# A change to a kernel

A Trainium2 kernel in raw Bass. Each change is traced through the code before it is run; then its result is given, and at the end why.

## The inputs

From the reference program:

~~~python
kernel_name = 'mk_prb_d2_jaxref_r8_0fd839'
~~~

The reference program's inputs, by name, type and shape:

~~~text
L0_attn_x: float32 [8, 512, 128]
L0_attn_W_qkv: float32 [128, 384]
L0_attn_W_proj: float32 [128, 128]
L0_attn_b_proj: float32 [128]
L0_attn_lambda_q1: float32 [4]
L0_attn_lambda_k1: float32 [4]
L0_attn_lambda_q2: float32 [4]
L0_attn_lambda_k2: float32 [4]
L0_attn_subln_w: float32 [8]
L0_ffn_weight: float32 [128, 128]
L0_ffn_bias: float32 [128]
L1_attn_w_qkv: float32 [128, 384]
L1_attn_w_proj: float32 [128, 128]
L1_ffn_k0: bool [256, 512]
L1_ffn_k1: bool [512, 512]
L1_ffn_k2: bool [512, 128]
L1_ffn_s0: float32 []
L1_ffn_s1: float32 []
L1_ffn_s2: float32 []
~~~

## The kernel

This version passes the check below. Parts that the changes do not touch are left out, as marked.

~~~python
from contextlib import ExitStack
import numpy as np
import concourse.bass as bass
from concourse import mybir
ALU = mybir.AluOpType
ACT = mybir.ActivationFunctionType
AX = mybir.AxisListType
F32 = mybir.dt.float32
F32R = mybir.dt.float32r
BF16 = mybir.dt.bfloat16
I32 = mybir.dt.int32
U8 = mybir.dt.uint8
P = 128
NSEQ, N, D = 8, 512, 128
T = N // P
H, HD = 16, 8
STEPS = 16
PARTS = 2
RING = 4
DQK = (4, 8)
MAPS = (2, 1)
ROWS = tuple(PARTS * PARTS * d for d in DQK)
THIRDS = 3
THIRD_ROWS = 8 * DQK[0]
Q_PLACES = ((0, slice(0, 3)), (1, slice(3, 6)), (2, slice(6, 7)))
K_PLACES = ((0, slice(0, 7, 3)), (1, slice(1, 5, 3)), (2, slice(2, 6, 3)))
LAST_PLACE, LAST_PART = 7, (2, 1)
TILES = 4
TILE_ROWS = 32
HEADS = (2 * H, H)
SCALE = (4 ** -0.5, 8 ** -0.5)
BOUND = (60.0, 84.0)
NORM_LIMIT = tuple(b * b * (1 - 2.0 ** -6) for b in BOUND)
VW = HD + 1
VHEAD = 2 * VW
VROW = (H - 1) * VHEAD + 32 + 2
FF = 512
NF = FF // P
BLOCK = 32
FP6_MAX = 7.5
SCALE_EPS = 1e-30
EPS = 1e-5
FLT_MAX = float(np.finfo(np.float32).max)
SQUARE_CLAMP = 2e19
LAMBDA_INIT = 0.8 - 0.6 * float(np.exp(-0.3 * 12))
RSQRT_SEED = float(0x5F3759DF)
NEWTON = 3
RSQRT_OPS = 2 + 3 * NEWTON
RSQRT_HALF = 2 + 3
WARM = 60
WARM_AGAIN = 16
ORDER = ([("A", 0), ("B", 0), ("A", 1), ("B", 1), ("C", 0)] + [(kind, b - (kind == "C")) for b in range(2, 6) for kind in "ABC"]
         + [("A", 6), ("B", 6), ("A", 7), ("B", 7), ("C", 5), ("C", 6), ("C", 7)])
UNITS = len(ORDER)
INDEX = {unit: u for u, unit in enumerate(ORDER)}
TAKER = dict(x_t0="dve", x_t1="dve", q0="dve", k0="dve", v0="dve", q1="dve", k1="dve", v1="dve",
             qk_norm1="dve", w_t="dve", quant_mm="dve",
             project0="dve", project1="dve", ff0="act", ff1="act", ff1_b="act", ff2="act", ff2_b="act", ff_t="dve",
             fast="dve")
PE_ONLY = ("ff1", "ff2")
PROLOGUE = [*(("norm0", 0, part) for part in range(5)), ("fast_cols", 0), ("x_t0", 0), ("bound0", 0),
            ("fast", 0, "q", 0), ("fast", 0, "q", 1), ("fast", 0, "k", 0), ("q0", 0), ("k0", 0), ("exact0", 0)]
FAST = (("q", 0), ("q", 1), ("k", 0), ("k", 1))
IN_BRANCH = (*(("fast", 0, *f) for f in FAST[:3]), ("q0", 0), ("k0", 0))
OWN_BANK = {("fast", 0, "q", 0): 4, ("fast", 0, "q", 1): 2, ("fast", 0, "k", 0): 5, ("q0", 0): None}
FIRST = [
    {0: [("v0", 0)], 1: [("fast", 0, "k", 1)], 3: [("setup", 0)], 5: [("quant", 0, 0), ("quant", 0, 1)],
     6: [("quant", 0, 2), ("quant", 0, 3), ("quant", 0, 4), ("quant", 0, 5)], 9: [("take", 0, "A", 0)],
     10: [("quant", 0, 6), ("quant_w", 0), ("norm0", 1, 0)], 12: [("norm0", 1, 1)], 13: [("w_t", 0), ("norm0", 1, 2)],
     14: [("quant_mm", 0), ("norm0", 1, 3)],
     15: [("norm0", 1, 4), ("x_t0", 1), ("regroup", 0, "A", 0), ("take", 0, "A", 1), ("regroup", 0, "A", 1)]},
    {0: [("lambda", 0)], 1: [("bias", 0), ("q0", 1)], 3: [("quant", 1, 0)], 4: [("quant", 1, 1), ("quant", 1, 2)], 5: [("k0", 1)],
     6: [("quant", 1, 3)], 7: [("quant", 1, 4), ("v0", 1)], 9: [("exact0", 1), ("take", 0, "B", 0)],
     10: [("regroup", 0, "B", 0), ("quant", 1, 5)], 11: [("quant", 1, 6)], 12: [("bias", 1)],
     13: [("quant_mm", 1), ("norm0", 2, 0), ("norm0", 2, 1)], 14: [("norm0", 2, 2), ("norm0", 2, 3)], 15: [("take", 0, "B", 1)]},
    {1: [("norm0", 2, 4), ("regroup", 0, "B", 1)], 2: [("x_t0", 2), ("combine", 0, 0), ("combine", 0, 1)],
     3: [("q0", 2), ("combine", 0, 2), ("combine", 0, 3), ("combine", 0, 4)], 4: [("k0", 2)], 5: [("combine", 0, 5)],
     6: [("out_t0", 0)], 7: [("exact0", 2)], 8: [("project0", 0), ("norm1", 0, 0)],
     9: [("take", 1, "A", 0), ("norm1", 0, 1), ("norm1", 0, 2), ("norm1", 0, 3)], 11: [("norm1", 0, 4), ("regroup", 1, "A", 0)],
     12: [("x_t1", 0)], 13: [("q1", 0)], 14: [("rope", 0, "q", 0), ("ff0", 0, 0)], 15: [("rope", 0, "q", 1), ("k1", 0)]},
    {0: [("take", 1, "A", 1), ("rope", 0, "k", 0)], 2: [("rope", 0, "k", 1), ("ff0", 0, 1)], 3: [("qk_norm1", 0)], 4: [("v1", 0)],
     5: [("exact1", 0), ("ff0", 0, 2)], 6: [("ff0", 0, 3)], 8: [("ff1", 0, 0)], 9: [("regroup", 1, "A", 1), ("take", 1, "B", 0)],
     10: [("regroup", 1, "B", 0)], 11: [("ff1_b", 0, 0)], 13: [("quant", 2, 0), ("quant", 2, 1), ("quant", 2, 2)],
     14: [("quant", 2, 3), ("quant", 2, 4), ("ff1", 0, 1)], 15: [("quant", 2, 5), ("quant", 2, 6)]},
    {0: [("ff1_b", 0, 1)], 1: [("ff1", 0, 2), ("take", 1, "B", 1), ("ff1_b", 0, 2)], 2: [("regroup", 1, "B", 1)],
     3: [("bias", 2), ("combine", 1, 0), ("combine", 1, 1), ("combine", 1, 2)], 4: [("quant_mm", 2)], 5: [("combine", 1, 3)],
     6: [("ff1", 0, 3), ("combine", 1, 4), ("ff1_b", 0, 3), ("combine", 1, 5), ("out_t0", 1)], 9: [("take", 0, "C", 0), ("v0", 2)],
     10: [("regroup", 0, "C", 0), ("project0", 1), ("norm1", 1, 0)], 11: [("norm1", 1, 1), ("norm1", 1, 2), ("norm1", 1, 3)],
     12: [("norm1", 1, 4), ("ff2", 0), ("ff2_b", 0)], 14: [("x_t1", 1)], 15: [("ff_t", 0)]},
]
LOOP = [
    {0: [("ff0", -1, 0)], 1: [("take", -2, "C", 1), ("ff0", -1, 1)], 2: [("regroup", -2, "C", 1), ("q1", -1)],
     4: [("rope", -1, "q", 0), ("rope", -1, "q", 1), ("ff0", -1, 2)], 5: [("out_t1", -2), ("k1", -1)],
     7: [("rope", -1, "k", 0), ("rope", -1, "k", 1), ("v1", -1)], 9: [("take", 0, "A", 0), ("qk_norm1", -1)], 10: [("ff0", -1, 3)],
     11: [("regroup", 0, "A", 0), ("project1", -2)], 12: [("exact1", -1)], 13: [("ff1", -1, 0), ("ff1_b", -1, 0), ("norm0", 1, 0)],
     14: [("ff1", -1, 1), ("norm0", 1, 1)], 15: [("ff1_b", -1, 1), ("norm0", 1, 2)]},
    {0: [("ff1", -1, 2), ("norm0", 1, 3)], 1: [("take", 0, "A", 1), ("norm0", 1, 4), ("ff1_b", -1, 2)],
     2: [("regroup", 0, "A", 1), ("x_t0", 1)], 3: [("quant", 1, 0)], 4: [("q0", 1)],
     5: [("quant", 1, 1), ("quant", 1, 2), ("quant", 1, 3)], 6: [("ff1", -1, 3), ("quant", 1, 4)], 7: [("ff1_b", -1, 3)],
     9: [("take", 0, "B", 0), ("k0", 1), ("quant", 1, 5)], 10: [("quant", 1, 6)], 11: [("regroup", 0, "B", 0)],
     12: [("bias", 1), ("quant_mm", 1)], 14: [("exact0", 1), ("ff2", -1)]},
    {1: [("take", 0, "B", 1), ("ff2_b", -1)], 2: [("regroup", 0, "B", 1)], 3: [("combine", 0, 0)], 4: [("v0", 1), ("combine", 0, 1)],
     5: [("combine", 0, 2), ("combine", 0, 3)], 6: [("ff_t", -1)], 7: [("combine", 0, 4)], 8: [("combine", 0, 5), ("out_t0", 0)],
     9: [("take", -1, "C", 0), ("regroup", -1, "C", 0), ("project0", 0), ("norm1", 0, 0)], 11: [("norm1", 0, 1), ("norm1", 0, 2)],
     13: [("norm1", 0, 3), ("norm1", 0, 4)], 14: [("x_t1", 0)]},
]
LAST = [
    {0: [("ff0", 5, 0)], 1: [("take", 4, "C", 1), ("ff0", 5, 1)],
     2: [("regroup", 4, "C", 1), ("q1", 5), ("rope", 5, "q", 0), ("rope", 5, "q", 1)], 3: [("out_t1", 4)], 4: [("ff0", 5, 2)],
     5: [("k1", 5)], 7: [("rope", 5, "k", 0), ("project1", 4)], 8: [("rope", 5, "k", 1), ("take", 6, "A", 0)], 9: [("ff0", 5, 3)],
     10: [("v1", 5)], 11: [("qk_norm1", 5)], 12: [("regroup", 6, "A", 0)],
     13: [("exact1", 5), ("ff1", 5, 0), ("ff1_b", 5, 0), ("norm0", 7, 0)], 14: [("norm0", 7, 1), ("ff1", 5, 1), ("norm0", 7, 2)],
     15: [("ff1_b", 5, 1)]},
    {0: [("ff1", 5, 2), ("norm0", 7, 3)], 1: [("take", 6, "A", 1), ("norm0", 7, 4), ("ff1_b", 5, 2)],
     2: [("regroup", 6, "A", 1), ("x_t0", 7), ("quant", 7, 0)], 3: [("quant", 7, 1)],
     4: [("q0", 7), ("quant", 7, 2), ("quant", 7, 3), ("quant", 7, 4), ("quant", 7, 5)], 6: [("ff1", 5, 3)],
     7: [("ff1_b", 5, 3), ("k0", 7)], 8: [("bias", 7)], 10: [("quant", 7, 6)], 11: [("take", 6, "B", 0), ("regroup", 6, "B", 0)],
     12: [("exact0", 7), ("v0", 7)], 14: [("ff2", 5)]},
    {0: [("ff2_b", 5)], 1: [("take", 6, "B", 1)], 2: [("regroup", 6, "B", 1), ("v_move", 5), ("combine", 6, 0)],
     3: [("combine", 6, 1), ("combine", 6, 2), ("ff_t", 5)], 4: [("combine", 6, 3)],
     5: [("combine", 6, 4), ("quant_mm", 7), ("combine", 6, 5)], 6: [("out_t0", 6)], 7: [("project0", 6), ("norm1", 6, 0)],
     9: [("take", 7, "A", 0)], 10: [("norm1", 6, 1), ("norm1", 6, 2), ("norm1", 6, 3)], 11: [("norm1", 6, 4)],
     12: [("regroup", 7, "A", 0), ("x_t1", 6)], 13: [("q1", 6)], 14: [("rope", 6, "q", 0), ("rope", 6, "q", 1), ("ff0", 6, 0)],
     15: [("k1", 6)]},
    {0: [("take", 7, "A", 1), ("regroup", 7, "A", 1)], 1: [("v1", 6)], 2: [("rope", 6, "k", 0), ("rope", 6, "k", 1), ("ff0", 6, 1)],
     4: [("qk_norm1", 6)], 5: [("ff0", 6, 2)], 6: [("exact1", 6), ("ff0", 6, 3)], 8: [("ff1", 6, 0)],
     9: [("take", 7, "B", 0), ("ff1_b", 6, 0)], 10: [("regroup", 7, "B", 0), ("ff1", 6, 1)], 12: [("ff1_b", 6, 1)],
     13: [("ff1", 6, 2)], 14: [("ff1_b", 6, 2)], 15: [("ff1", 6, 3), ("ff1_b", 6, 3)]},
    {1: [("take", 7, "B", 1), ("regroup", 7, "B", 1), ("ff2", 6), ("ff2_b", 6)],
     2: [("v_move", 6), ("combine", 7, 0), ("combine", 7, 1)], 3: [("combine", 7, 2), ("combine", 7, 3)],
     4: [("combine", 7, 4), ("combine", 7, 5), ("ff_t", 6)], 5: [("out_t0", 7)], 6: [("project0", 7), ("norm1", 7, 0)],
     7: [("norm1", 7, 1)], 8: [("norm1", 7, 2)], 9: [("take", 5, "C", 0)],
     10: [("norm1", 7, 3), ("norm1", 7, 4), ("regroup", 5, "C", 0)], 11: [("x_t1", 7)], 12: [("q1", 7)],
     13: [("rope", 7, "q", 0), ("rope", 7, "q", 1), ("ff0", 7, 0)], 14: [("k1", 7), ("rope", 7, "k", 0)]},
    {1: [("take", 5, "C", 1), ("v1", 7)], 2: [("rope", 7, "k", 1), ("regroup", 5, "C", 1)], 3: [("qk_norm1", 7)], 4: [("out_t1", 5)],
     5: [("project1", 5)], 6: [("ff0", 7, 1)], 7: [("ff0", 7, 2)], 8: [("exact1", 7), ("take", 6, "C", 0)], 9: [("ff0", 7, 3)],
     10: [("regroup", 6, "C", 0)], 11: [("ff1", 7, 0), ("ff1_b", 7, 0)], 14: [("ff1", 7, 1), ("ff1_b", 7, 1)]},
    {1: [("take", 6, "C", 1)], 2: [("regroup", 6, "C", 1)], 3: [("out_t1", 6), ("project1", 6)], 6: [("ff1", 7, 2), ("ff1_b", 7, 2)],
     7: [("ff1", 7, 3), ("ff1_b", 7, 3)], 9: [("ff2", 7), ("take", 7, "C", 0)], 10: [("regroup", 7, "C", 0)], 12: [("ff2_b", 7)],
     15: [("ff_t", 7)]},
]
EPILOGUE = [("take", 7, "C", 1), ("regroup", 7, "C", 1), ("out_t1", 7), ("project1", 7)]
def of_body(table, b):
    return {s: [(name, b + off, *args) for name, off, *args in items] for s, items in table.items()}
TABLE = [*FIRST, *(of_body(table, b) for b in range(2, 6) for table in LOOP), *LAST]
LAST_JOB = EPILOGUE[-1]
def is_job(item):
    return item[0] in TAKER and item[0] not in PE_ONLY
class Plan:
    def __init__(self):
        self.made, self.taken, self.before = {}, {}, {}
        n, last = dict(dve=0, act=0), None
        for item in [*PROLOGUE, *(item for table in TABLE for s in range(STEPS) for item in table.get(s, [])), *EPILOGUE]:
            own_bank = item in OWN_BANK
            if item[0] in TAKER or item[0] in ("exact0", "exact1"):
                self.before[item] = None if own_bank else last
            if is_job(item):
# ... lines 158 to 162 left out
PLAN = Plan()
# ... lines 164 to 177 left out
    def pairs(self, s):
        return [(2 * (self.first_step + s) + half) % 3 for half in range(2)]
    def slot(self, s):
        return (self.first_step + s) % 3
def values_free(layer, b):
    U = Unit(INDEX["C" if layer else "A", b])
    earlier = [u for u in range(U.u) if Unit(u).v == U.v]
    return STEPS * (earlier[-1] + 1) if earlier else 0
def rows(ap, n):
    return ap.unsqueeze(len(ap.shape)).broadcast_to(list(ap.shape) + [n])
def two_layers(nc, x_in, w_qkv0, w_proj0, b_proj0, lq1, lk1, lq2, lk2, subln, w_ffn0, b_ffn0,
               w_qkv1, w_proj1, k0, k1, k2, s0, s1, s2, rope, out):
    with ExitStack() as ctx:
        def sb(name, shape, dt):
            return ctx.enter_context(nc.sbuf_tensor(name, shape, dt))
        def sem(name):
            return ctx.enter_context(nc.semaphore(name))
        ps_s = ctx.enter_context(nc.psum_tensor("ps_s", [P, 6, N], F32))
        ps_pv = ctx.enter_context(nc.psum_tensor("ps_pv", [P, N], F32))
        ps_misc = ctx.enter_context(nc.psum_tensor("ps_misc", [P, N], F32))
# ... lines 198 to 250 left out
        q_blk = sb("q_blk", [P, 3, N // BLOCK], F32)
        fast = sb("fast", [P, 38], F32)
        fast_low, fast_sign, fast_ones = fast[:, 32:34], fast[:, 34:36], fast[:, 36:38]
        fast_w, fast_hi = tmp[:, 2, :], h0_lo
        recip = sb("recip", [P, N // BLOCK, 2], F32)
# ... lines 256 to 264 left out
        parts_dram = nc.dram_tensor("parts_dram", [1 + NSEQ, 2, 4 * P, N], F32, kind="Internal").ap()
        thirds_dram = nc.dram_tensor("thirds_dram", [NSEQ - 1, 2, 8 * P, N], BF16, kind="Internal").ap()
# ... lines 267 to 272 left out
        fast_rounded = sem("fast_rounded")
# ... lines 274 to 311 left out
        job_made = sem("job_made")
# ... lines 313 to 318 left out
        qk_loaded = dict(A0=sem("qk_loaded_a0"), B0=sem("qk_loaded_b0"), A=sem("qk_loaded_a"), B=sem("qk_loaded_b"),
                         C=sem("qk_loaded_c"), D=sem("qk_loaded_d"))
# ... lines 321 to 332 left out
        LN_OPS = 7 + RSQRT_OPS
        SPLIT_OPS = 2
        ROPE_OPS = 3
        QUANT_OPS, QUANT_W_OPS = 15, 13
        QUANT_AT = (0, 4, 5, 7, 9, 11, 13, 15)
        COMBINE_OPS = 7 + RSQRT_OPS
        SHIFT_OPS, SHIFT_ADDED = (3, 1, 1), 3
        BOUND_OPS, BOUND0_OPS = 8, 5
        GEN_HEADS = (HEADS[0], HEADS[1], HEADS[0])
        GEN_MADE = tuple(n * T + 1 for n in GEN_HEADS)
        GEN_USES = (HEADS[0] * T + 1, HEADS[1] * T + 8, HEADS[0] * T + 14)
        W_DMAS, FF_DMAS = 20, 5
        SETUP_OPS = 23
        FAST_OPS = 6
        K_ONES = 16 * 2 * TILES
        FIRST_WRITTEN = 16 * PARTS
        LOADED = 16 * 2 * TILES
        SHIFTED = 16 * PARTS
        THIRD_OPS = 2
        THIRDS_WRITTEN = 16 * MAPS[0] * (THIRDS + 1)
        def loaded(U):
            return LOADED * (U.times + 1) - (16 * TILES if U.u == 0 else 0)
        def general(layer, b):
            return (1, b) if layer == 1 else (0, 0) if b == 0 else (2, b - 1)
        TAKEN = dict(dve=job_taken, act=job_taken_act)
        def wait(eng, s, value):
            if value > 0:
                eng.wait_ge(s, value)
        def wait_taken(eng, item):
            e, n = PLAN.taken[item]
            eng.wait_ge(TAKEN[e], n)
        def own_instruction(eng):
            eng.sem_inc(waits_passed, 1)
        def operands(U):
            q, k = (q_c, k_c) if U.layer == 1 or U.first else (q_ab, k_ab)
            return q, k, (4 if U.stack in ("A0", "B", "D") else 0), 4
        def flag_of(layer, b):
            p = 1 + b if layer == 1 else 0
            return flags[0:1, p:p + 1]
        def bank_of(item):
            if item in OWN_BANK:
                return ps_pv[:] if OWN_BANK[item] is None else ps_s[:, OWN_BANK[item], :]
            return ps_misc[:]
        def parts_of(layer, b, i):
            return parts_dram[1 + b if layer == 1 else 0, i].rearrange("(s a p) n -> s a p n", s=MAPS[layer], a=PARTS * PARTS)
        def thirds_of(b, i):
            return thirds_dram[b - 1, i].rearrange("(s a p) n -> s a p n", s=MAPS[0], a=8)
# ... lines 380 to 392 left out
        def write_last(eng, b):
            eng.wait_ge(shift_ops[1], SHIFT_OPS[1] * (b + 1))
            own_instruction(eng)
            for i in range(2):
                eng.dma_start(parts_of(1, b, i)[0, 3], qk_parts[:, i, 1].bitcast(F32)).then_inc(parts_written[i], 16)
        def write_thirds(eng, b, i):
            times = 2 * (b - 1) + i + 1
            eng.wait_ge(thirds_made, THIRD_OPS * times)
            eng.wait_ge(rest_split, THIRD_OPS * times)
            own_instruction(eng)
            n = P // MAPS[0]
            for m in range(MAPS[0]):
                r = slice(n * m, n * (m + 1))
                for a, at in (Q_PLACES, K_PLACES)[i]:
                    dst = thirds_of(b, i)[m, at].rearrange("a p n -> p a n")
                    eng.dma_start(dst, qk_thirds[r, i, a].unsqueeze(1).broadcast_to([n, dst.shape[1], N])).then_inc(thirds_written[i], 16)
        def write_last_third(eng, b):
            eng.wait_ge(shift_ops[2], SHIFT_OPS[2] * b)
            own_instruction(eng)
            n = P // MAPS[0]
            for i in range(2):
                for m in range(MAPS[0]):
                    r = slice(n * m, n * (m + 1))
                    eng.dma_start(thirds_of(b, i)[m, LAST_PLACE], qk_thirds[r, i, LAST_PART[i]]).then_inc(thirds_written[i], 16)
        def parts_done(times):
            return 16 * (PARTS + 1) * times
# ... lines 419 to 443 left out
        def clear_shift(eng, U, first):
            slot, n = operands(U)[2:]
            for i in range(PARTS):
                eng.dma_start(q_c[ROWS[0] + i::TILE_ROWS, slot + first:slot + n].bitcast(F32),
                              shifts[0:TILES * (n - first), i, :].bitcast(F32)).then_inc(shift_cleared[U.stack], 16)
        def spread_shift(eng, kind):
            h0 = H if kind == "B" else 0
            for i in range(PARTS):
                eng.dma_start(beside[kind][ROWS[0] + i::TILE_ROWS].bitcast(F32),
                              shifts[h0:h0 + H, i, :].bitcast(F32)).then_inc(shift_spread, 16)
        def unit(kind, b):
            return Unit(INDEX[kind, b])
        def x_of(b):
            return x_ring[:, b % RING]
        waiting_values = x_ring[:, 4 % RING]
        def own_values(place):
            return v_aug[:, place, :, 0:H * VHEAD].rearrange("p t (h e) -> p t h e", h=H)[:, :, :, VW:VW + HD]
# ... lines 461 to 467 left out
            def load_qk(U):
                load(sp, U, 0)
                load(sp, U, 1)
            def scores_done(U):
                sp.wait_ge(scores_made, 2 * U.first_step)
            def writes(layer, b):
                for i in range(2):
                    if layer == 0:
                        write_thirds(sp, b, i)
                    else:
                        write(sp, 1, b, i, [0], parts_written[i])
            def load_weights():
                sp.dma_start(w1_raw, w_qkv1[:, 0:2 * D]).then_inc(w_loaded, 16)
                sp.dma_start(w1_v[:], w_qkv1[:, 2 * D:3 * D]).then_inc(w_loaded, 16)
                sp.dma_start(wf_raw, w_ffn0).then_inc(w_loaded, 16)
                sp.dma_start(bias[:, 0, :], b_proj0.partition_broadcast(P)).then_inc(w_loaded, 16)
                sp.dma_start(bias[:, 1, :], b_ffn0.partition_broadcast(P)).then_inc(w_loaded, 16)
                for i, v in enumerate((lq1, lk1, lq2, lk2)):
                    sp.dma_start(lam_in[:, i, :], v.partition_broadcast(P)).then_inc(w_loaded, 16)
                for w, w_proj in ((wp0, w_proj0), (wp1, w_proj1)):
                    by_row = w_proj.rearrange("(a j e) d -> j a e d", j=4, e=HD)
                    for j in range(4):
                        sp.dma_start(w[32 * j:32 * j + 32, :], by_row[j]).then_inc(w_loaded, 16)
            def load_factors():
                for i, v in enumerate((s0, s1, s2)):
                    sp.dma_start(s_bc[:, i:i + 1], v.partition_broadcast(P)).then_inc(w_loaded, 16)
# ... lines 494 to 554 left out
        def _(pool):
# ... lines 556 to 568 left out
            nc.gpsimd.tensor_tensor(quant[:, 0:2 * D], w0_qk[:].rearrange("p i d -> p (i d)"), w0_qk[:].rearrange("p i d -> p (i d)"),
                                    ALU.mult).then_inc(w0_squared, 1)
            pool.dma_start(k0_u8, k0.rearrange("(a p) f -> p a f", p=P)).then_inc(ff_loaded, 16)
            pool.dma_start(k1_u8, k1.rearrange("(a p) f -> p a f", p=P)).then_inc(ff_loaded, 16)
            pool.dma_start(k2_u8, k2.rearrange("(a p) f -> p a f", p=P)).then_inc(ff_loaded, 16)
# ... lines 574 to 578 left out
            def load_x(b, loaded):
                pool.dma_start(x_of(b), x_dram[b].rearrange("p (t d) -> p t d", t=T)).then_inc(loaded, 16)
# ... lines 581 to 584 left out
            def split_xn(b):
                wait_taken(pool, ("x_t1", b))
                own_instruction(pool)
                nc.gpsimd.tensor_copy(xn_hi, xn_ts[1][:]).then_inc(xn_split, 1)
                pool.wait_ge(xn_split, 2 * b + 1)
                nc.gpsimd.tensor_tensor(xn_lo, xn_ts[1][:], xn_hi.bitcast(F32), ALU.subtract).then_inc(xn_split, 1)
            def split_rest(b, i):
                times = 2 * (b - 1) + i
                pool.wait_ge(thirds_made, THIRD_OPS * (times + 1))
                nc.gpsimd.tensor_copy(qk_thirds[:, i, 1], qk_rest[:]).then_inc(rest_split, 1)
                pool.wait_ge(rest_split, THIRD_OPS * times + 1)
                nc.gpsimd.tensor_tensor(qk_thirds[:, i, 2], qk_rest[:], qk_thirds[:, i, 1], ALU.subtract).then_inc(rest_split, 1)
            def store(b):
                if b == NSEQ - 1:
                    return
                wait_taken(pool, ("project1", b))
                own_instruction(pool)
                pool.dma_start(out[b].rearrange("(p t) d -> p t d", t=T), x_of(b)).then_inc(stored, 16)
            def load_next(b):
                if RING <= b < NSEQ:
                    pool.wait_ge(stored, 16 * (b - RING + 1))
                    load_x(b, x_loaded)
            def move_values(b):
                wait_taken(pool, ("v1", b))
                pool.wait_ge(pv_made, values_free(1, b))
                nc.gpsimd.tensor_copy(own_values(unit("C", b).v), waiting_values.rearrange("p t (h e) -> p t h e", h=H)).then_inc(v_moved, 1)
            def run(items):
                for name, b, *_ in items:
                    if name in ("q0", "k0") and b > 0:
                        split_rest(b, "qk".index(name[0]))
                    elif name == "v_move":
                        move_values(b)
                    elif name == "x_t1":
                        split_xn(b)
                        load_next(b + 2)
                    elif name == "project1":
                        store(b)
# ... lines 622 to 627 left out
        def _(act):
            def job(item):
                if not is_job(item) or PLAN.taken[item][0] != "act":
                    return
                name, b = item[:2]
                act.wait_ge(job_made, PLAN.made[item])
                if name in ("ff0", "ff1_b"):
                    wait(act, ff_split, 2 * (2 * NF * b + (0 if name == "ff0" else NF) + item[2]))
                    nc.scalar.activation(ff_out[:], ps_misc[:], ACT.Relu).then_inc(job_taken_act, 1)
                elif name == "ff2_b":
                    nc.scalar.mul(ff_out[:], ps_misc[:], small[:, 14:15]).then_inc(job_taken_act, 1)
# ... lines 639 to 645 left out
            def fast_weights(n):
                i, slot = "qk".index(FAST[n][0]), FAST[n][1]
                dst = fast_w[:, n * P:(n + 1) * P].rearrange("p (g r) -> p g r", g=TILES)[:, :, 0:ROWS[0]].rearrange("p g (a d) -> p g a d", d=DQK[0])
                src = w0_raw[:, i * D + slot * H:i * D + (slot + 1) * H].rearrange("p (g d) -> p g d", g=TILES)
                nc.scalar.copy(dst, src.unsqueeze(2).broadcast_to([P, TILES, PARTS * PARTS, DQK[0]])).then_inc(fast_w_made, 1)
# ... lines 651 to 660 left out
            act.wait_ge(fast_ops, FAST_OPS)
            for n, f in enumerate(FAST[:3]):
                act.wait_ge(job_made, PLAN.made["fast", 0, *f])
                i = "qk".index(f[0])
                nc.scalar.activation(fast_hi[:, n, :], bank_of(("fast", 0, *f)), ACT.Identity, bias=fast_ones[:, i:i + 1],
                                     scale=fast_sign[:, i:i + 1]).then_inc(fast_rounded, 1)
            for i, name in enumerate(("q0", "k0")):
                act.wait_ge(job_made, PLAN.made[name, 0])
                nc.scalar.copy(qk_parts[:, i, 0, :], bank_of((name, 0))).then_inc(first_hi, 1)
            for u in range(UNITS):
                U = Unit(u)
                for s in range(STEPS):
                    S = U.first_step + s
# ... lines 674 to 687 left out
        def _(pe):
            def transposes(dst, src):
                for t in range(T):
                    ins = nc.tensor.transpose(dst[:, t * P:(t + 1) * P], src(t), ident[:])
                return ins
            def in_columns(ps, w, x):
                for j in range(4):
                    c = slice(32 * j, 32 * j + 32)
                    ins = nc.tensor.matmul(ps[c, :], w[:, c], x, start=True, stop=True)
                return ins
            def products(ps, w, hi, lo, start, stop):
                nc.tensor.matmul(ps, w, hi, start=start, stop=False)
                return nc.tensor.matmul(ps, w, lo, start=False, stop=stop)
            def job(item):
                name, b, *args = item
                ps = bank_of(item)
                def after(*earlier):
                    wait_taken(pe, earlier)
# ... lines 706 to 714 left out
                elif name in ("x_t0", "x_t1"):
# ... lines 716 to 719 left out
                    else:
                        ins = transposes(ps, lambda t: xn[:, t, :])
                elif name == "fast":
                    after("x_t0", b)
                    pe.wait_ge(first_half, 1)
                    n = FAST.index(tuple(args))
                    pe.wait_ge(fast_w_made, n + 1)
                    ins = in_columns(ps, fast_w[:, n * P:(n + 1) * P], xn_t[:])
                elif name in ("q0", "k0", "q1", "k1"):
                    after("x_t" + name[1], b)
                    if item == ("q0", 0):
                        pe.wait_ge(w0_made, 4)
                    w = (w0_qk if layer == 0 else w1_qk)[:, 0 if name[0] == "q" else 1, :]
# ... lines 733 to 774 left out
            def heads_within(layer, b):
                if layer == 0:
                    pe.wait_ge(bound0_ops, BOUND0_OPS)
                else:
                    pe.wait_ge(bound_ops, BOUND_OPS * (b + 1))
                own_instruction(pe)
                return pe.value_load(flag_of(layer, b))
            def exact_max(layer, b, holds):
                ps = ps_misc[:]
                way, times = general(layer, b)
                n = GEN_HEADS[way]
                parts = THIRDS if way == 2 else PARTS
                qm, k = ((h0_hi, qk_parts), (h1_hi, qk_parts), (q_masked, qk_thirds))[way]
                with pe.If(holds != 32):
                    e, taken = PLAN.before[f"exact{layer}", b]
                    pe.wait_ge(TAKEN[e], taken)
                    base = GEN_USES[way] * times + 1
                    own_instruction(pe)
                    with pe.Fori(0, n) as j:
                        pe.wait_ge(gen_masked[way], n * times + j + 1)
                        for t in range(T):
                            pe.wait_ge(gen_taken[way], base + T * j + t)
                            for a in range(parts):
                                for c in range(parts):
                                    ins = nc.tensor.matmul(ps, qm[:, a, t * P:(t + 1) * P], k[:, 1, c, :],
                                                           start=a + c == 0, stop=a + c == 2 * parts - 2)
                            ins.then_inc(gen_made[way], 1)
                    pe.wait_ge(gen_taken[way], base + T * n + (0, 1, 1)[way])
                    transposes(ps, lambda t: row_wide[:, t] if way == 2 else row_max[:, t * 2 * H:t * 2 * H + P]).then_inc(gen_made[way], 1)
                    pe.wait_ge(gen_taken[way], base + GEN_USES[way])
                    if way == 0:
                        pe.wait_ge(shift_added, SHIFT_ADDED)
                with pe.Else():
                    pe.sem_inc(gen_made[way], GEN_MADE[way])
            def scores(U, s):
                S = U.first_step + s
                g, c = s // 4, s % 4
                q, k, slot0, _ = operands(U)
                n = U.rows
                wait(pe, exps_made, 2 * S - 1)
                for j in range(4):
                    h = 4 * g + j
                    row, slot = TILE_ROWS * (h % TILES), slot0 + h // TILES
                    bank = 2 * U.pairs(s)[j // 2] + j % 2
                    ins = nc.tensor.matmul(ps_s[:, bank, :], k[row:row + n, slot, c * P:(c + 1) * P], q[row:row + n, slot, :],
                                           start=True, stop=True)
                    if j % 2 == 1:
                        ins.then_inc(scores_made, 1)
            def pv(U, s):
                S = U.first_step + s
                g, c = s // 4, s % 4
                odd = g % 2
                pe.wait_ge(exps_made, 2 * S + 2)
                if s % 8 == 0:
                    wait(pe, pv_taken, 2 * U.u + s // 8)
                if s == 0:
                    wait_taken(pe, (f"v{U.layer}", U.b))
                    if U.layer == 1 and U.b in (5, 6):
                        pe.wait_ge(v_moved, U.b - 4)
                for j in range(4):
                    a = (4 * g + j) * VHEAD + (0 if odd else VW)
                    ins = nc.tensor.matmul(ps_pv[32 * j:32 * j + 32, :], v_aug[:, U.v, c, a:a + 32], probs[:, U.slot(s), j, :],
                                           start=c == 0 and not odd, stop=c == 3 and odd == 1)
                ins.then_inc(pv_made, 1)
            def run(items, holds=None):
                for item in items:
                    if item[0] in TAKER:
                        job(item)
                    elif item[0] in ("exact0", "exact1"):
                        exact_max(int(item[0][-1]), item[1], holds)
                    elif item[0] == "bound0":
                        pe.wait_ge(ones_made, 1)
                        pe.wait_ge(w0_squared, 1)
                        nc.tensor.matmul(ps_s[0:32, 3, 0:2 * D], ff_out[:, 0:32], quant[:, 0:2 * D], start=True, stop=True).then_inc(w0_summed, 1)
            def warm(n):
                for _ in range(n):
                    nc.tensor.transpose(ps_s[:, 0, 0:P], ident[:], ident[:])
            pe.wait_ge(pool_made, 2)
            warm(WARM)
            run(PROLOGUE[:-1])
            exact_max(0, 0, heads_within(0, 0))
            for u in range(UNITS):
                U = Unit(u)
                for s in range(STEPS):
                    if u == 0:
                        if s == 0:
                            warm(WARM_AGAIN)
                            wait_taken(pe, ("fast", 0, "k", 0))
                        elif s == 4:
                            wait_taken(pe, ("fast", 0, "k", 1))
                        elif s == 8:
                            pe.wait_ge(qk_loaded["A0"], loaded(U))
                            pe.wait_ge(first_k_loaded, 16 * TILES)
                            pe.wait_ge(k_ones_loaded, K_ONES)
                            pe.wait_ge(shift_cleared["A0"], SHIFTED)
                    elif s == 0:
                        pe.wait_ge(qk_loaded[U.stack], loaded(U))
                        if U.first:
                            pe.wait_ge(shift_cleared[U.stack], SHIFTED)
                    scores(U, s)
                    items = TABLE[u].get(s, [])
                    exact = items and items[0][0] in ("exact0", "exact1")
                    holds = heads_within(int(items[0][0][-1]), items[0][1]) if exact else None
                    if s >= 2:
                        pv(U, s - 2)
                    elif u > 0:
                        pv(Unit(u - 1), STEPS - 2 + s)
                    run(items, holds)
            for s in range(STEPS - 2, STEPS):
                pv(Unit(UNITS - 1), s)
            run(EPILOGUE)
        @block.vector
        def _(dve):
            last = []
            def settled():
                if last:
                    dve.wait_ge(*last)
            def rsqrt(v, y, a, b, yi, s, base, n, half):
                if half == 0:
                    dve.wait_ge(s, base + n)
                    nc.vector.tensor_scalar(yi, v.bitcast(I32), 1, None, ALU.logical_shift_right).then_inc(s, 1)
                    dve.wait_ge(s, base + n + 1)
                    nc.vector.tensor_scalar(y.bitcast(I32), yi, -1.0, RSQRT_SEED, ALU.mult, ALU.add).then_inc(s, 1)
                n += 2 if half == 0 else RSQRT_HALF
                for _ in range(1 if half == 0 else NEWTON - 1):
                    dve.wait_ge(s, base + n)
                    nc.vector.tensor_tensor(a, y, y, ALU.mult).then_inc(s, 1)
                    dve.wait_ge(s, base + n + 1)
                    nc.vector.scalar_tensor_tensor(b, a, -0.5, v, ALU.mult, ALU.mult).then_inc(s, 1)
                    dve.wait_ge(s, base + n + 2)
                    nc.vector.scalar_tensor_tensor(y, b, 1.5, y, ALU.add, ALU.mult).then_inc(s, 1)
                    n += 3
                return n
            def layer_norm(layer, b, part):
                ops, base = norm_ops[layer], b * LN_OPS
                xc = tmp[:, 0, :].rearrange("p (t d) -> p t d", t=T)
                sq = tmp[:, 1, :].rearrange("p (t d) -> p t d", t=T)
                st = [stat[:, i, 0:T] for i in range(6)]
                settled()
                if part == 0:
                    x = x_of(b)
                    if (layer, b) == (0, 1):
                        dve.wait_ge(x1_loaded, 16)
                    elif layer == 0 and b > 1:
                        dve.wait_ge(x_loaded, 16 * (max(b, RING - 1) - 1))
                    own_instruction(dve)
                    nc.vector.tensor_reduce(st[0], x, AX.X, ALU.add).then_inc(ops, 1)
                    dve.wait_ge(ops, base + 1)
                    nc.vector.tensor_scalar(st[1], st[0], 1.0 / D, None, ALU.mult).then_inc(ops, 1)
                    dve.wait_ge(ops, base + 2)
                    nc.vector.tensor_tensor(xc, x, rows(st[1], D), ALU.subtract).then_inc(ops, 1)
                    n = 3
                elif part == 1:
                    nc.vector.tensor_tensor(sq, xc, xc, ALU.mult).then_inc(ops, 1)
                    dve.wait_ge(ops, base + 4)
                    nc.vector.tensor_reduce(st[0], sq, AX.X, ALU.add).then_inc(ops, 1)
                    dve.wait_ge(ops, base + 5)
                    nc.vector.tensor_scalar(st[2], st[0], 1.0 / D, EPS, ALU.mult, ALU.add).then_inc(ops, 1)
                    n = 6
                elif part in (2, 3):
                    n = rsqrt(st[2], st[3], st[4], st[5], stat_i[:, 0:T], ops, base, 6, part - 2)
                else:
                    nc.vector.tensor_tensor(xn[:], xc, rows(st[3], D), ALU.mult).then_inc(ops, 1)
                    n = LN_OPS
                last[:] = ops, base + n
            def quantise(b, part):
                ops, base, F = (quant_ops, b * QUANT_OPS, N) if b is not None else (quant_w_ops, 0, D)
                nb = F // BLOCK
                amax, sc, r = (q_blk[:, i, 0:nb] for i in range(3))
                xs, p2, t = (tmp[:, i, 0:F] for i in range(3))
                x = quant[:] if b is not None else wf_raw
                blk = lambda a: a.rearrange("p (b e) -> p b e", e=BLOCK)
                done = [QUANT_AT[part] if b is not None else 0]
                settled()
                def step(ins):
                    ins.then_inc(ops, 1)
                    done[0] += 1
                    last[:] = ops, base + done[0]
                    dve.wait_ge(*last)
# ... lines 954 to 1013 left out
            def square(b, i):
                hi = qk_parts[:, i, 0, :].bitcast(F32)
                nc.vector.tensor_tensor(qk_sq[:, i, :], hi, hi, ALU.mult).then_inc(bound_ops, 1)
                last[:] = bound_ops, BOUND_OPS * b + i + 1
            finished = [0]
            def parts_free(b, i):
                if b == 0:
                    dve.wait_ge(first_written[i], FIRST_WRITTEN)
                    dve.wait_ge(second_written[i], FIRST_WRITTEN)
                else:
                    dve.wait_ge(parts_written[i], parts_done(b))
# ... lines 1025 to 1041 left out
            def split_ff(name, b, f):
                hi, lo = ((h0_hi, h0_lo) if name == "ff0" else (h1_hi, h1_lo))
                hi, lo = hi[:, f, :], lo[:, f, :]
                n = 2 * (2 * NF * b + (0 if name == "ff0" else NF) + f)
                wait_taken(dve, (name, b, f))
                settled()
                nc.vector.tensor_copy(hi, ff_out[:]).then_inc(ff_split, 1)
                dve.wait_ge(ff_split, n + 1)
                nc.vector.tensor_tensor(lo, ff_out[:], hi.bitcast(F32), ALU.subtract).then_inc(ff_split, 1)
                last[:] = ff_split, n + 2
            def job(item):
# ... lines 1053 to 1073 left out
                def taken(ins):
                    ins.then_inc(job_taken, 1)
                    last[:] = job_taken, n
# ... lines 1077 to 1080 left out
                elif name in ("x_t0", "x_t1"):
                    if item == ("x_t1", 0):
                        dve.wait_ge(shift_spread, 2 * SHIFTED)
                    taken(nc.vector.tensor_copy(xn_ts[layer][:], ps))
                elif name == "fast":
                    n, i = FAST.index(tuple(args)), "qk".index(args[0])
                    nc.vector.tensor_scalar(fast_hi[:, n, :], ps, fast_sign[:, i:i + 1], fast_ones[:, i:i + 1], ALU.mult,
                                            ALU.add).then_inc(fast_rounded, 1)
                    taken(fast_operand(n))
                elif name in ("q0", "k0", "q1", "k1"):
                    i = 0 if name[0] == "q" else 1
                    if layer == 0:
# ... lines 1093 to 1139 left out
            def fast_operand(n):
                i, slot = "qk".index(FAST[n][0]), FAST[n][1]
                dve.wait_ge(fast_rounded, n + 1)
                return nc.vector.scalar_tensor_tensor((q_c, k_c)[i][:, 4 + slot, :], bank_of(("fast", 0, *FAST[n])), fast_low[:, i:i + 1],
                                                      fast_hi[:, n, :].bitcast(F32), ALU.mult, ALU.add)
            def first_parts():
                for n in range(3):
                    fast_operand(n).then_inc(job_taken, 1)
                for i, name in enumerate(("q0", "k0")):
                    ps, (hi, lo) = bank_of((name, 0)), (qk_parts[:, i, a, :] for a in range(PARTS))
                    dve.wait_ge(job_made, PLAN.made[name, 0])
                    dve.wait_ge(first_hi, i + 1)
                    nc.vector.tensor_tensor(lo, ps, hi.bitcast(F32), ALU.subtract).then_inc(split_ops[0], SPLIT_OPS)
                    dve.wait_ge(split_ops[0], (i + 1) * SPLIT_OPS)
                    dve.sem_inc(job_taken, 1)
            def fast_columns():
                settled()
                nc.vector.tensor_reduce(fast[:, 0:32], ident[:].rearrange("p (g r) -> p r g", g=TILES), AX.X, ALU.add).then_inc(fast_ops, 1)
                dve.wait_ge(fast_ops, 1)
                nc.vector.tensor_reduce(fast_low[:, 0:1], fast[:, 8:16], AX.X, ALU.add).then_inc(fast_ops, 1)
                nc.vector.tensor_reduce(fast_low[:, 1:2], fast[:, 4:12], AX.X, ALU.add).then_inc(fast_ops, 1)
                nc.vector.memset(fast_ones[:, 0:1], 0.0).then_inc(fast_ops, 1)
                nc.vector.tensor_reduce(fast_ones[:, 1:2], fast[:, 16:18], AX.X, ALU.add).then_inc(fast_ops, 1)
                dve.wait_ge(fast_ops, 5)
                nc.vector.tensor_scalar(fast_sign, fast_low, -2.0, 1.0, ALU.mult, ALU.add).then_inc(fast_ops, 1)
                last[:] = fast_ops, FAST_OPS
# ... lines 1166 to 1179 left out
            def exact_first():
# ... lines 1181 to 1183 left out
                with dve.If(bound0_holds[0] != 32):
# ... lines 1185 to 1202 left out
                    for kind in "AB":
                        U = unit(kind, 0)
# ... lines 1205 to 1230 left out
                    def step(ins):
                        nonlocal done
                        ins.then_inc(gen_taken[2], 1)
                        done += 1
                        dve.wait_ge(gen_taken[2], done)
# ... lines 1236 to 1280 left out
                    def step(ins):
                        nonlocal done
                        ins.then_inc(gen_taken[1], 1)
                        done += 1
                        dve.wait_ge(gen_taken[1], done)
# ... lines 1286 to 1325 left out
            def add_bias(b):
                settled()
                two = bias[:, 0, :].unsqueeze(1).broadcast_to([P, T, D])
                nc.vector.tensor_tensor(x_of(b), x_of(b), two, ALU.add).then_inc(bias_added, 1)
                last[:] = bias_added, b + 1
            def take_pair(b, kind, pr):
                u = INDEX[kind, b]
                dve.wait_ge(pv_made, STEPS * u + 8 * (pr + 1))
                settled()
                nc.vector.transpose(pv_sb[:], ps_pv[:]).then_inc(pv_taken, 1)
                last[:] = pv_taken, 2 * u + pr + 1
            def regroup(b, kind, pr):
                G = 2 * INDEX[kind, b] + pr
                v = pv_sb[:].rearrange("p (c r) -> p c r", r=BLOCK)[:, :, 0:2 * VW].rearrange("p c (o e) -> p c o e", o=2)
                dst = heads[:, 0 if kind == "A" else 1].rearrange("p t d -> p (t d)")
                dst = dst.rearrange("p (c a o e) -> p a c o e", a=2, o=2, e=HD)[:, pr]
                settled()
                nc.vector.reciprocal(recip[:], v[:, :, :, HD]).then_inc(recip_ops, 1)
                dve.wait_ge(recip_ops, G + 1)
                nc.vector.tensor_tensor(dst, v[:, :, :, 0:HD], rows(recip[:], HD), ALU.mult).then_inc(regroup_ops, 1)
                last[:] = regroup_ops, G + 1
            def turn_out(layer, b):
                settled()
                src = quant[:] if layer == 0 else heads[:, 1].rearrange("p t d -> p (t d)")
                nc.vector.transpose(out_t[:], src).then_inc(out_made[layer], 1)
                last[:] = out_made[layer], b + 1
            done = [0]
            def setup(ins):
                ins.then_inc(setup_ops, 1)
                done[0] += 1
                last[:] = setup_ops, done[0]
            def setup_first():
                dve.wait_ge(pool_made, 2)
                for m in range(2):
                    setup(nc.vector.tensor_reduce(head_mask[:, m * H:(m + 1) * H].rearrange("p (g l) -> p g l", g=TILES),
                                                  ident[:].rearrange("p (s d g l) -> p s g l d", s=2, l=4, g=TILES)[:, m], AX.X, ALU.add))
                setup(nc.vector.tensor_reduce(head_mask[:, 32:48], ident[:].rearrange("p (d h) -> p h d", h=H), AX.X, ALU.add))
                settled()
                for m in range(2):
                    setup(nc.vector.tensor_copy(head_sel[:, m * H:(m + 1) * H], head_mask[:, 32:48]))
# ... lines 1366 to 1399 left out
            def setup_lambda():
                settled()
                dve.wait_ge(lam_exped, 1)
                setup(nc.vector.tensor_tensor(small[:, 6:7], small[:, 5:6], small[:, 4:5], ALU.subtract))
                settled()
                setup(nc.vector.tensor_scalar(small[:, 8:9], small[:, 6:7], LAMBDA_INIT, None, ALU.subtract))
                assert done[0] == SETUP_OPS, done[0]
            def run(items):
                for item in items:
# ... lines 1409 to 1417 left out
                    elif name == "combine":
                        combine(b, *args)
                    elif name in ("exact0", "exact1"):
                        (exact_max0 if name == "exact0" else exact_max1)(b)
                    elif name == "rope":
                        rope(b, *args)
# ... lines 1424 to 1450 left out
def rope_table():
    inv_freq = (1.0 / np.float32(10000.0) ** (np.arange(0, HD, 2, dtype=np.float32) / np.float32(HD))).astype(np.float32)
    token = (np.arange(P)[None, :] * T + np.arange(T)[:, None]).reshape(-1).astype(np.float32)
    angle = (token[None, :] * inv_freq[:, None]).astype(np.float32).astype(np.float64)
    table = np.stack([np.cos(angle), np.sin(angle)]).astype(np.float32)
    table = np.repeat(table, 2 * H, axis=1)
    even = np.arange(P) // H % 2 == 0
    table[1, even] = -table[1, even]
    return np.ascontiguousarray(table)
_INS = ['L0_attn_x', 'L0_attn_W_qkv', 'L0_attn_W_proj', 'L0_attn_b_proj', 'L0_attn_lambda_q1', 'L0_attn_lambda_k1',
        'L0_attn_lambda_q2', 'L0_attn_lambda_k2', 'L0_attn_subln_w', 'L0_ffn_weight', 'L0_ffn_bias', 'L1_attn_w_qkv',
        'L1_attn_w_proj', 'L1_ffn_k0', 'L1_ffn_k1', 'L1_ffn_k2', 'L1_ffn_s0', 'L1_ffn_s1', 'L1_ffn_s2', 'rope']
def kernel(**inputs):
# ... lines 1464 to 1468 left out
    given['L0_attn_subln_w'] = _np.tile(_np.asarray(given['L0_attn_subln_w']), H).reshape(P, 1)
# ... lines 1470 to 1473 left out
    for name in _INS:
        a = _np.ascontiguousarray(given[name])
        arrays[f"in_{name}_dram"] = a
        args.append(nc.dram_tensor(f"in_{name}_dram", a.shape, _mybir.dt.from_np(a.dtype), kind="ExternalInput").ap())
    out = nc.dram_tensor("out_0_dram", (NSEQ, N, D), _mybir.dt.float32, kind="ExternalOutput").ap()
# ... lines 1479 to 1482 left out
~~~

## The check

Each version is built for the chip and then run in the instruction-level simulator with its race detector on. The run must end, and the outputs must be finite and agree with the reference within bounds. A version can fail by a data race, a semaphore race, a deadlock, NaN or inf, wrong values, a read of memory that it has not written, or a refusal by the build. The simulator fills memory that was never written with NaN and refuses most reads of bytes that still belong to an earlier tile.

## Change 1, to the kernel above

~~~diff
--- before.py
+++ after.py
@@ -48,7 +48,6 @@
 RSQRT_OPS = 2 + 3 * NEWTON
 RSQRT_HALF = 2 + 3
 WARM = 60
-WARM_AGAIN = 16
 ORDER = ([("A", 0), ("B", 0), ("A", 1), ("B", 1), ("C", 0)] + [(kind, b - (kind == "C")) for b in range(2, 6) for kind in "ABC"]
          + [("A", 6), ("B", 6), ("A", 7), ("B", 7), ("C", 5), ("C", 6), ("C", 7)])
 UNITS = len(ORDER)
@@ -59,10 +58,10 @@
              fast="dve")
 PE_ONLY = ("ff1", "ff2")
 PROLOGUE = [*(("norm0", 0, part) for part in range(5)), ("fast_cols", 0), ("x_t0", 0), ("bound0", 0),
-            ("fast", 0, "q", 0), ("fast", 0, "q", 1), ("fast", 0, "k", 0), ("q0", 0), ("k0", 0), ("exact0", 0)]
-FAST = (("q", 0), ("q", 1), ("k", 0), ("k", 1))
+            ("fast", 0, "q", 0), ("fast", 0, "k", 0), ("fast", 0, "q", 1), ("q0", 0), ("k0", 0), ("exact0", 0)]
+FAST = (("q", 0), ("k", 0), ("q", 1), ("k", 1))
 IN_BRANCH = (*(("fast", 0, *f) for f in FAST[:3]), ("q0", 0), ("k0", 0))
-OWN_BANK = {("fast", 0, "q", 0): 4, ("fast", 0, "q", 1): 2, ("fast", 0, "k", 0): 5, ("q0", 0): None}
+OWN_BANK = {("fast", 0, "q", 0): 4, ("fast", 0, "k", 0): 2, ("fast", 0, "q", 1): 5, ("q0", 0): None}
 FIRST = [
     {0: [("v0", 0)], 1: [("fast", 0, "k", 1)], 3: [("setup", 0)], 5: [("quant", 0, 0), ("quant", 0, 1)],
      6: [("quant", 0, 2), ("quant", 0, 3), ("quant", 0, 4), ("quant", 0, 5)], 9: [("take", 0, "A", 0)],
@@ -858,8 +857,9 @@
                 for s in range(STEPS):
                     if u == 0:
                         if s == 0:
-                            warm(WARM_AGAIN)
                             wait_taken(pe, ("fast", 0, "k", 0))
+                        elif s == 1:
+                            wait_taken(pe, ("fast", 0, "q", 1))
                         elif s == 4:
                             wait_taken(pe, ("fast", 0, "k", 1))
                         elif s == 8:
~~~

### Trace

1. Hunks, in order.
 (a) The constant `WARM_AGAIN` goes.
 (b) `PROLOGUE` and `FAST` are reordered from q0, q1, k0 to q0, k0, q1, with k1 still fourth. `IN_BRANCH` follows `FAST[:3]`. `OWN_BANK` puts fast k0 in bank 2 and fast q1 in bank 5; fast q0 stays in 4.
 (c) At unit 0, `warm(WARM_AGAIN)`, which wrote bank 0, goes. The wait for fast k0 stays at s == 0, and a wait for fast q1 is added at s == 1.

2. Are numbers and order consistent on all engines? TensorE runs `run(PROLOGUE[:-1])`, so `job_made` rises for x_t0, q0, k0, q1, then q0 and k0 proper. ScalarE loops `enumerate(FAST[:3])`, waits `PLAN.made["fast", 0, *f]`, and writes `fast_hi[:, n, :]` with `i` taken from the name. VectorE's `first_parts` calls `fast_operand(n)` for n = 0, 1, 2, each adding 1 to `job_taken`. All three follow the same order, so Plan's count in item order (partly unseen) matches the increments. With x_t0 as take 1, fast q0, k0, q1 would be 2, 3, 4, and the two `dve.sem_inc(job_taken, 1)` give 5 and 6.

3. Does n still select matching data? `fast_weights(n)` writes `fast_w[:, n * P:(n + 1) * P]` from the columns of `FAST[n]`. TensorE uses `n = FAST.index(tuple(args))` and waits `fast_w_made` >= n+1. n = 1 now holds k slot 0 columns (offset D), n = 2 q slot 1 columns. `fast_operand(1)` writes `k_c[:, 4, :]` from bank 2, with `fast_low[:, 1:2]`. `fast_operand(2)` writes `q_c[:, 5, :]` from bank 5, with column 0. Each index comes through `FAST`. The calls of `fast_weights` on ScalarE are left out.

4. Which operands does step 0 read? U is A0, so slot0 = 4 and slot = 4 + g. Steps 0 to 3 read slot 4 of `q_c` and `k_c`; steps 4 to 7 read slot 5. At s = 0 the wait is take 3, the k0 operand. The VectorE queue is strict FIFO by the Trainium skill's PSUM page, and the k0 instruction comes after q0's in it. Could the count reach 3 without both? Only VectorE increments `job_taken` in these lines, once per take, so 3 needs x_t0, q0 and k0. Slot 5 of q is take 4, waited for at s = 1, before its read at s = 4; slot 5 of k is waited for at s = 4. All operand reads are covered.

5. Could scores write a bank still being read? `pairs(0)` = 0, 1: banks 0 to 3. `pairs(1)` = 2, 0: banks 4, 5, 0, 1. `pairs(2)` = 1, 2: banks 2 to 5. At step 0, bank 2 holds fast k0. ScalarE's read finished before `fast_rounded` reached 2, and VectorE's read ends with take 3, so bank 2 is clear. Bank 3 held the bound0 sums; `heads_within` waits `bound0_ops` >= 5 first, though bound0's body is left out. During step 0, VectorE and ScalarE may still read bank 5, a different bank; the Trainium skill's PSUM page says different banks run clean. Step 1 writes banks 4 and 5 after take 4. That new wait is the line that keeps bank 5 free.

6. Could starting earlier expose ps_pv or ps_misc? q0 sits in ps_pv and k0 in ps_misc, split after q1's operand. At step 0 PE runs `v0` into ps_misc; job's wait is partly unseen but rests on `PLAN.before`, built from an unchanged set of `OWN_BANK` keys. `pv(U, 0)` comes at s = 2, behind `wait_taken(pe, ("v0", 0))`; v0's take follows q0's in the VectorE stream. So ps_pv is free by then.

7. Does fast k1 at step 1 still work? Its index is still 3 and its bank ps_misc. ScalarE contributes three to `fast_rounded`, VectorE the fourth, and `fast_operand(3)` waits for 4. This agrees with the old count.

8. Can the new wait hang? Take 4 needs `fast_rounded` >= 3, which needs `job_made` for q1, a prologue matmul issued before unit 0. Nothing in it needs step 0's scores or exps. It completes.

9. What else did the removed warm transposes carry? They incremented no semaphore and wrote only bank 0, which scores overwrite with `start=True`. No printed line uses `WARM_AGAIN` any longer.

10. No fault was found. The riskiest access is step 1's score write into bank 5, closed by `wait_taken(pe, ("fast", 0, "q", 1))`; the residue is the unseen ScalarE calls of `fast_weights`. The forecast is a pass.

Verdict before the run: it passes the check (chance of passing: 92 in 100).

### Result

The version passed the check. It also gave the right result on a Trainium2 chip.

## Why change 1 passed

A near version failed with a data race:

~~~text
PsumBankConflict: PSUM bank conflict (core 0): PE WRITE(ps_s) and the earlier Activation READ(ps_s) both use PSUM bank 2, partitions 0-31, and nothing orders them: the earlier instruction is Activation instruction #20 and engine PE is only synchronized with Activation instructions through #19.
Prior Instruction I-865 : ACT Activation wait:S[job_made]>=4 out=[dt.float32r@h0_lo_set+1024:[[2048, 128], [1, 512]]] in=[dt.float32@ps_s_set+1024:[[3072, 128], [1, 512]], dt.float32@fast_set+36:[[38, 128], [1, 1]], dt.float32@fast_set+34:[[38, 128], [1, 1]], 0] func=ActivationFunctionType.Identity  update:S[fast_rounded]++1
[cut]
~~~

From that version to this one:

~~~diff
--- before.py
+++ after.py
@@ -62,5 +62,5 @@
 FAST = (("q", 0), ("k", 0), ("q", 1), ("k", 1))
 IN_BRANCH = (*(("fast", 0, *f) for f in FAST[:3]), ("q0", 0), ("k0", 0))
-OWN_BANK = {("fast", 0, "q", 0): 4, ("fast", 0, "q", 1): 2, ("fast", 0, "k", 0): 5, ("q0", 0): None}
+OWN_BANK = {("fast", 0, "q", 0): 4, ("fast", 0, "k", 0): 2, ("fast", 0, "q", 1): 5, ("q0", 0): None}
 FIRST = [
     {0: [("v0", 0)], 1: [("fast", 0, "k", 1)], 3: [("setup", 0)], 5: [("quant", 0, 0), ("quant", 0, 1)],
@@ -859,4 +859,6 @@
                         if s == 0:
                             wait_taken(pe, ("fast", 0, "k", 0))
+                        elif s == 1:
+                            wait_taken(pe, ("fast", 0, "q", 1))
                         elif s == 4:
                             wait_taken(pe, ("fast", 0, "k", 1))
~~~

The weakest place is a score write into a bank that still holds a fast product. At unit 0, `pairs(0)` is 0, 1, so step 0 writes banks 0 to 3; `pairs(1)` is 2, 0, so step 1 writes 4, 5, 0, 1. Step 0 waits only for `("fast", 0, "k", 0)`, which the new order makes take 3.

The near version already had k0 before q1 but kept q1 in bank 2. Its message shows ScalarE reading `ps_s_set+1024`, bank 2, after `job_made` >= 4, into `h0_lo_set+1024`: n = 2, q1. PE was synchronized only through Activation #19, likely k0's read, which take 3 implies through `fast_rounded`. The PE write is likely step 0's score.

Here bank 2 holds k0, whose two reads precede take 3. q1 is in bank 5, first overwritten at step 1, behind `wait_taken(pe, ("fast", 0, "q", 1))`. Without that wait, `exps_made` at step 1 would cover ScalarE's read if, as is likely, ScalarE's left-out lines increment it. For VectorE's read in `fast_operand(2)` no other wait is printed, but `v0` at step 0 overwrites k0's `ps_misc`, so its left-out wait on `PLAN.before` may cover that read too. The bank swap without the wait was not run.

The deciding rule, from the PSUM skill page and the message, is that two engines on one bank and quadrant must be ordered. Before the change k0 was the third fast job, so its take covered q1 in bank 2.

The trace in hindsight. Step 5 decided it: it listed the banks of steps 0, 1 and 2, gave both reads of bank 2 before take 3, and named the step 1 wait that frees bank 5. Recounted, the takes 1 to 6, the banks, slots 4 and 5 and the four `fast_rounded` increments all agree. Step 5 calls the new wait the line that keeps bank 5 free: the wait is enough, but nothing shown proves it the only cover, because the left-out wait of `v0` that step 6 mentions may do the same. Step 2 rested partly on the unseen part of `Plan`, step 3 on the unseen calls of `fast_weights`, step 5 on bound0's body and step 6 on job's left-out wait. The near message's `job_made` >= 4 confirms q1's count, and the passing run meets the doubts about the unseen parts.

To carry over. When producers are reordered behind a cumulative take count, list for each consumer step the PSUM banks it overwrites and check that the take it waits for, or another of its waits, still follows every engine's last read of each bank.
